# A change to a kernel

A Trainium2 kernel in raw Bass. Each change is traced through the code before it is run; then its result is given, and at the end why.

## The inputs

The reference program's inputs, by name, type and shape:

~~~text
x: float32 [4, 512, 128]
ctx_1024: float32 [4, 77, 128]
mask_BxSxS2_ff1: float32 [4, 512, 77]
mask_BxS2_bf0: bool [4, 77]
mask_BxS2_bf1: bool [4, 77]
g_xattn: float32 [4]
g_ffn: float32 [4]
L0_xattn_Wq: float32 [128, 128]
L0_xattn_bq: float32 [128]
L0_xattn_Wk: float32 [128, 128]
L0_xattn_bk: float32 [128]
L0_xattn_Wv: float32 [128, 128]
L0_xattn_bv: float32 [128]
L0_ffn_W_fc: float32 [512, 128]
L0_ffn_ln_w: float32 [512]
L0_ffn_ln_b: float32 [512]
L0_ffn_W_proj: float32 [128, 512]
L1_xattn_Wq: float32 [128, 128]
L1_xattn_bq: float32 [128]
L1_xattn_Wk: float32 [128, 128]
L1_xattn_bk: float32 [128]
L1_xattn_Wv: float32 [128, 128]
L1_xattn_bv: float32 [128]
L1_xattn_Wo: float32 [128, 128]
L1_xattn_bo: float32 [128]
L1_xattn_logit_scale: float32 [16]
L1_xattn_bias_table: float32 [257, 16]
L1_ffn_gate_w: float32 [128, 64]
L1_ffn_gate_b: float32 [64]
L1_ffn_w1: float32 [64, 128, 512]
L1_ffn_b1: float32 [64, 512]
L1_ffn_w2: float32 [64, 512, 128]
L1_ffn_b2: float32 [64, 128]
L2_xattn_ln_x_g: float32 [128]
L2_xattn_ln_x_b: float32 [128]
L2_xattn_ln_l_g: float32 [128]
L2_xattn_ln_l_b: float32 [128]
L2_xattn_qn_g: float32 [64]
L2_xattn_kn_g: float32 [64]
L2_xattn_Wq: float32 [128, 1024]
L2_xattn_Wkv: float32 [128, 2048]
L2_xattn_Wout: float32 [1024, 128]
L2_xattn_bout: float32 [128]
L2_ffn_router_w: float32 [128, 8]
L2_ffn_w1: float32 [8, 128, 352]
L2_ffn_v1: float32 [8, 128, 352]
L2_ffn_w2: float32 [8, 352, 128]
L2_ffn_bias: float32 [128]
L3_xattn_Wq: float32 [128, 128]
L3_xattn_Wk: float32 [128, 128]
L3_xattn_Wv: float32 [128, 128]
L3_xattn_Wo: float32 [128, 128]
L3_xattn_q_norm_w: float32 [8]
L3_xattn_k_norm_w: float32 [8]
L3_ffn_Wg: float32 [16, 128]
L3_ffn_We_gate: float32 [16, 64, 128]
L3_ffn_We_up: float32 [16, 64, 128]
L3_ffn_We_down: float32 [16, 128, 64]
L3_ffn_Ws_gate: float32 [256, 128]
L3_ffn_Ws_up: float32 [256, 128]
L3_ffn_Ws_down: float32 [128, 256]
L3_ffn_Wsg: float32 [1, 128]
~~~

## The kernel

This version passes the check below. Parts that the changes do not touch are left out, as marked.

~~~python
from contextlib import ExitStack, contextmanager
import concourse.bass as bass
import numpy as np
from concourse import mybir
F32 = mybir.dt.float32
BF16 = mybir.dt.bfloat16
I32 = mybir.dt.int32
U32 = mybir.dt.uint32
ALU = mybir.AluOpType
ACT = mybir.ActivationFunctionType
AX = mybir.AxisListType
B, S, D = 4, 512, 128
# ... lines 13 to 17 left out
H, DH = 16, 8
# ... lines 19 to 91 left out
def layer_norm(c, name, pieces, loads=None, scratch=None, eps=LN_EPS):
# ... lines 93 to 95 left out
    with ExitStack() as ctx, c.phase():
# ... lines 97 to 101 left out
        centred, squared, var_ready, logged, rstd_ready, normed, shifted = (
            c.sem(f"{name}_{s}") for s in ("centred", "squared", "var_ready", "logged", "rstd_ready", "normed", "shifted"))
        with nc.Block() as block:
# ... lines 105 to 109 left out
            def _(pe):
# ... lines 111 to 115 left out
                for i, (src, _, w, _, _) in enumerate(pieces):
                    if i >= 4:
                        pe.wait_ge(normed, i - 3)
# ... lines 119 to 124 left out
            def _(act):
                def scale(i):
                    w, (factor, addend) = pieces[i][2:4]
                    act.wait_ge(var_ready, i + 1)
                    if i >= 2:
                        act.wait_ge(normed, i - 1)
                    nc.scalar.activation(lnv[:, i % 2, :w], var[:, i % 4, :w], ACT.Ln, bias=addend,
# ... lines 132 to 145 left out
            def _(dve):
                shifts = 0
                for i, (_, dst, w, _, affine) in enumerate(pieces):
                    dve.wait_ge(rstd_ready, i + 1)
                    if affine is None:
                        nc.vector.tensor_tensor(dst, cen[:, i % 4, :w], rstd[:, i % 2, :w],
                                                ALU.mult).then_inc(normed, 1)
# ... lines 153 to 156 left out
                    nc.vector.scalar_tensor_tensor(out=dst, in0=cen[:, i % 4, :w], scalar=gain, in1=rstd[:, i % 2, :w],
                                                   op0=ALU.mult, op1=ALU.mult).then_inc(normed, 1)
                    dve.wait_ge(normed, i + 1)
                    nc.vector.tensor_scalar(dst, dst, shift, None, ALU.add).then_inc(shifted, 1)
                    shifts += 1
                dve.wait_ge(normed, n)
# ... lines 163 to 175 left out
def ternary_ffn(c, name, gate, weights, more_loads):
# ... lines 177 to 181 left out
    with ExitStack() as ctx, c.phase():
# ... lines 183 to 195 left out
        sp_, sq_, ssum = sb("sp", [P, S]), sb("sqq", [P, S]), sb("ssum", [P, 2, S])
# ... lines 197 to 201 left out
        (centred, squared, var_ready, logged, rstd_ready, normed) = (
            sem(n) for n in ("centred", "squared", "var_ready", "logged", "rstd_ready", "normed"))
# ... lines 204 to 210 left out
        with nc.Block() as block:
# ... lines 212 to 215 left out
            def _(pe):
                def up(n):
# ... lines 218 to 220 left out
                    if j == 0:
                        pe.wait_ge(normed, b + 1)
# ... lines 223 to 282 left out
            def _(act):
                def scale(b):
                    act.wait_ge(var_ready, b + 1)
                    if b >= 2:
                        act.wait_ge(normed, b - 1)
                    nc.scalar.activation(lnv[:, b % 2, :], HP[:, b % 2, :], ACT.Ln, bias=LN_EPS).then_inc(logged, 1)
# ... lines 289 to 317 left out
                def root(i, j):
                    act.wait_ge(var_made, j)
                    nc.scalar.activation(lv[:, i:j, :], v[:, i:j, :], ACT.Ln, bias=LN_EPS).then_inc(v_log, 1)
# ... lines 321 to 327 left out
            def _(dve):
                def normal(b):
                    dve.wait_ge(rstd_ready, b + 1)
                    nc.vector.tensor_tensor(c.xn[:, tokens(b)], CY[:, b, :], rstd[:, b % 2, :],
                                            ALU.mult).then_inc(normed, 1)
# ... lines 333 to 523 left out
def sorted_glu_moe(c, name, gate, more_loads):
# ... lines 525 to 529 left out
    with ExitStack() as whole, c.phase():
# ... lines 531 to 537 left out
        with ExitStack() as ctx:
# ... lines 539 to 552 left out
            with ExitStack() as own:
# ... lines 554 to 586 left out
                (centred, squared, var_ready, logged, rstd_ready, normed) = (
                    sem(n) for n in ("centred", "squared", "var_ready", "logged", "rstd_ready", "normed"))
# ... lines 589 to 593 left out
                with nc.Block() as block:
# ... lines 595 to 607 left out
                    def _(pe):
# ... lines 609 to 614 left out
                        def route(b):
                            pe.wait_ge(normed, b + 1)
# ... lines 617 to 664 left out
                    def _(act):
# ... lines 666 to 670 left out
                        def scale(b):
                            act.wait_ge(var_ready, b + 1)
                            if b >= 2:
                                act.wait_ge(normed, b - 1)
                            nc.scalar.activation(lnv[:, b % 2, :], VAR[:, b % 2, :], ACT.Ln,
# ... lines 676 to 706 left out
                    def _(dve):
                        def normal(b):
                            dve.wait_ge(rstd_ready, b + 1)
                            nc.vector.tensor_tensor(c.xn[:, tokens(b)], CEN[:, b, :], rstd[:, b % 2, :],
                                                    ALU.mult).then_inc(normed, 1)
# ... lines 712 to 1051 left out
def shared_moe(c, name, gate, weights, out):
# ... lines 1053 to 1056 left out
    with ExitStack() as ctx, c.phase():
# ... lines 1058 to 1083 left out
        (centred, squared, var_ready, logged, rstd_ready, normed, pair_made) = (
            sem(n) for n in ("centred", "squared", "var_ready", "logged", "rstd_ready", "normed", "pair_made"))
# ... lines 1086 to 1100 left out
        with nc.Block() as block:
# ... lines 1102 to 1118 left out
            def _(pe):
# ... lines 1120 to 1125 left out
                def route(first, last, bank):
                    pe.wait_ge(normed, last)
# ... lines 1128 to 1168 left out
                for n in range(N):
                    b, u = divmod(n, U)
                    if n < 2:
                        pe.wait_ge(normed, 2 * n + 2)
# ... lines 1173 to 1204 left out
            def _(act):
                def scale(b):
                    act.wait_ge(var_ready, b + 1)
                    if b >= 2:
                        act.wait_ge(normed, b - 1)
                    nc.scalar.activation(lnv[:, b % 2, :], BP[:, b % 2, :], ACT.Ln, bias=LN_EPS).then_inc(logged, 1)
# ... lines 1211 to 1248 left out
            def _(dve):
                steps = 0
                def normal(b):
                    dve.wait_ge(rstd_ready, b + 1)
                    nc.vector.tensor_tensor(c.xn[:, tokens(b)], GU[:, b, :], rstd[:, b % 2, :],
                                            ALU.mult).then_inc(normed, 1)
# ... lines 1255 to 1318 left out
                def spread(n):
# ... lines 1320 to 1346 left out
                for n in range(N):
# ... lines 1348 to 1357 left out
                    spread(n)
# ... lines 1359 to 1397 left out
def capacity_moe(c, name, gate, ring):
# ... lines 1399 to 1402 left out
    with ExitStack() as whole, c.phase():
# ... lines 1404 to 1408 left out
        with ExitStack() as ctx:
# ... lines 1410 to 1421 left out
            with ExitStack() as own:
# ... lines 1423 to 1445 left out
                (centred, squared, var_ready, logged, rstd_ready, normed) = (
                    sem(n) for n in ("centred", "squared", "var_ready", "logged", "rstd_ready", "normed"))
# ... lines 1448 to 1456 left out
                with nc.Block() as block:
# ... lines 1458 to 1468 left out
                    def _(pe):
# ... lines 1470 to 1475 left out
                        def route(b):
                            pe.wait_ge(normed, b + 1)
# ... lines 1478 to 1540 left out
                    def _(act):
# ... lines 1542 to 1546 left out
                        def scale(b):
                            act.wait_ge(var_ready, b + 1)
                            if b >= 2:
                                act.wait_ge(normed, b - 1)
                            nc.scalar.activation(lnv[:, b % 2, :], VAR[:, b % 2, :], ACT.Ln,
# ... lines 1552 to 1592 left out
                    def _(dve):
                        def normal(b):
                            dve.wait_ge(rstd_ready, b + 1)
                            nc.vector.tensor_tensor(c.xn[:, tokens(b)], CEN[:, b, :], rstd[:, b % 2, :],
                                                    ALU.mult).then_inc(normed, 1)
# ... lines 1598 to 1889 left out
def latent_attention(c, name, gate):
    nc, d = c.nc, c.dram
    NP, HD, NK = 8, 64, 5
    R = B * NP
    RAW, HS = 3, S // 2
    with ExitStack() as ctx, c.phase():
# ... lines 1896 to 1902 left out
        Wq, Wk, Wv = (sb(n, [P, NP * P]) for n in ("Wq", "Wk", "Wv"))
        Wo = sb("Wo", [P, NP, P])
# ... lines 1905 to 1907 left out
        ones64 = sb("ones64", [P, HD])
# ... lines 1909 to 1914 left out
        knc, kncb = sb("knc", [P, NP, B * SK]), sb("kncb", [P, NP, B * SK], BF16)
        V = sb("V", [P, 2, QT, S])
        Vc = sb("Vc", [P, B, NP * P])
        sq, clip, lnn, rn = (sb(n, [P, 2, S]) for n in ("sq", "clip", "lnn", "rn"))
        rms_rows, den_rows = sb("rms_rows", [P, HS]), sb("den_rows", [P, HS])
# ... lines 1920 to 1925 left out
        lnd, rden = sb("lnd", [P, S]), sb("rden", [P, S])
        on = sb("on", [P, NP, S])
# ... lines 1928 to 1930 left out
        MS, QK = ps("MS", [P, 2, S]), ps("QK", [P, 2, S])
        DEN, O = MS[:, 0, :], MS[:, 1, :]
        QP, KP = QK[:, 0, :], QK[:, 1, :]
        turned, first_turned = DEN[:, 0:S // 2].bitcast(BF16), SP[:, 0, 0:S // 2].bitcast(BF16)
# ... lines 1935 to 1937 left out
        PIECES = [(c.xT[:, b * S:(b + 1) * S], c.xn[:, b * S:(b + 1) * S], S, twice, 2, TP[:, 0, :] if b == 0 else DEN,
# ... lines 1939 to 1944 left out
        def n_sq(i):
            return on[:, 2 + i % 2, :]
        def n_ln(i):
            return on[:, 4 + i % 2, :]
        def n_rs(i):
            return on[:, 6 + i % 2, :]
# ... lines 1951 to 1956 left out
        def roots_of(g):
            return on[:, 0:2, :] if g == 1 else rn[:, :, :]
# ... lines 1959 to 1962 left out
        (q_ready, k_ready, q_squared, k_squared, ms_ready, ms_clipped, ms_log, ms_rms, q_normed, k_normed, q_cast,
         k_cast) = (sem(n) for n in (
            "q_ready", "k_ready", "q_squared", "k_squared", "ms_ready", "ms_clipped", "ms_log", "ms_rms", "q_normed",
            "k_normed", "q_cast", "k_cast"))
        q_spread, k_spread, den_spread, o_kept = (sem(n) for n in ("q_spread", "k_spread", "den_spread", "o_kept"))
        (c_ready, c_squared, cs_ready, c_clipped, c_log, c_rms, c_normed, c_cast) = (sem(n) for n in (
            "c_ready", "c_squared", "cs_ready", "c_clipped", "c_log", "c_rms", "c_normed", "c_cast"))
        (v_ready, v_copied, s_ready, s_used, nm_made, nm_turned, negm_ready, t_ready, p_ready, added, summed, pv_done,
         den_made, den_log, den_ready, o_normed, y_ready, x_updated) = (sem(n) for n in (
            "v_ready", "v_copied", "s_ready", "s_used", "nm_made", "nm_turned", "negm_ready", "t_ready", "p_ready",
            "added", "summed", "pv_done", "den_made", "den_log", "den_ready", "o_normed", "y_ready", "x_updated"))
        FIRST_V = QT + 1
        def half(h):
            return slice(HD * h, HD * h + HD)
        def k_squares(g):
            return 2 * g + 2 if g < RAW else 2 * RAW + g - RAW + 1
        def width(k):
            return SK if k == 0 else P
        def keys_of(r, k):
            b, p = divmod(r, NP)
            if k == 0:
                return lambda h: knc[half(h), p, b * SK:(b + 1) * SK]
            return lambda h: kn[half(h), r % 4, (k - 1) * P:k * P]
        def values_of(r, k):
            b, p = divmod(r, NP)
            g = r // 4
            if k == 0:
                return lambda h: Vc[0:SK, b, p * P + HD * h:p * P + HD * h + HD]
            at = (p % 4) * P
            return lambda h: V[:, g % 2, k - 1, at + HD * h:at + HD * h + HD]
        def group(r):
            return r // 4 + 1
        def has_values(r):
            return 0 <= r and group(r) < R // 4
        def v_count(r):
            return min(r + 1, R - 4)
        with nc.Block() as block:
            @block.sync
            def _(sp):
                sp.dma_start(vec[:, :], d["A2_vec"]).then_inc(vec_in, 16)
                for dst, src in ((Wq, "A2_Wq"), (Wk, "A2_Wk")):
                    sp.dma_start(dst[:, :], d[src]).then_inc(qk_in, 16)
                sp.dma_start(rowm[0:SK, :], d["rowmask2"]).then_inc(masks_in, 16)
                sp.dma_start(keym[:, :], d["keymask2"].partition_broadcast(P)).then_inc(masks_in, 16)
# ... lines 2007 to 2034 stand in the diff
                    src, _, w, _, _, bank, _ = PIECES[i]
                    if i == 2:
                        pe.wait_ge(ms_clipped, 3)
                    if i >= 3:
                        pe.wait_ge(n_normed, i)
                    nc.tensor.matmul(bank[:, 0:w], c.center[:, :], src, start=True, stop=True).then_inc(n_centred, 1)
                def variance(i):
                    w, bank = PIECES[i][2], PIECES[i][6]
                    pe.wait_ge(n_squared, i + 1)
                    if i >= 3:
                        pe.wait_ge(n_logged, i)
                    nc.tensor.matmul(bank[:, 0:w], c.mean[:, :], n_sq(i)[:, 0:w], start=True,
                                     stop=True).then_inc(n_var, 1)
                def project(g):
                    b, p = divmod(g, NP)
# ... lines 2050 to 2052 left out
                    if g >= 3:
                        pe.wait_ge(k_normed, g)
# ... lines 2055 to 2058 left out
                def means(g):
# ... lines 2060 to 2062 left out
                    if g >= RAW:
                        for j in range(2):
                            for n in range(2):
                                at = 32 * (2 * j + n)
                                mm = nc.tensor.matmul(MS[at:at + 32, 0, 0:HS], blk[:, HD - 16:HD + 16],
                                                      mine[:, j, n * HS:(n + 1) * HS], start=True, stop=True)
                        mm.then_inc(ms_ready, 1)
                        return
                    for h in range(2):
                        nc.tensor.matmul(MS[half(h), 0, :], ones64[half(h), :], mine[half(h), 0, :], start=True,
                                         stop=True)
                        mm = nc.tensor.matmul(MS[half(1 - h), 1, :], ones64[half(h), :], mine[half(h), 1, :],
# ... lines 2075 to 2103 left out
                def first_values(i):
                    bank = (DEN, O, QP, KP, QP)[i]
                    if i == 0:
                        pe.wait_ge(v_in, 16)
                        pe.wait_ge(ms_clipped, 1)
# ... lines 2109 to 2119 left out
                def later_values(i):
                    b, j = divmod(i, 2)
                    pe.wait_ge(k_normed, i + 4)
                    nc.tensor.matmul(KP[0:SK, :], cn[:, b * SK:(b + 1) * SK], Wv[:, j * S:(j + 1) * S], start=True,
                                     stop=True).then_inc(later_ready, 1)
                def maxima(g, u):
                    b, p = divmod(g, NP)
# ... lines 2127 to 2135 left out
                    if u == QT and g < NP:
                        pe.wait_ge(c_cast, p // 2 + 1)
                    if u < QT:
                        for h in range(2):
                            mm = nc.tensor.matmul(SP[:, h, :], qnb[half(h), g % 4, u * P:(u + 1) * P],
                                                  knb[half(h), g % 4, :], start=True, stop=True)
                    else:
                        for h in range(2):
                            nc.tensor.matmul(SP[:, h, 0:QT * SK].rearrange("q (t k) -> q t k", t=QT),
                                             c.onesb[half(h), :],
                                             negQ[half(h), b:b + 1, :].broadcast_to([HD, QT, SK]),
                                             start=True, stop=False, skip_group_check=True)
                        for t in range(QT):
                            for h in range(2):
                                mm = nc.tensor.matmul(SP[:, h, t * SK:(t + 1) * SK],
                                                      qnb[half(h), g % 4, t * P:(t + 1) * P],
                                                      kncb[half(h), p, b * SK:(b + 1) * SK],
# ... lines 2153 to 2160 left out
                def scores(r, k):
                    n, keys = width(k), keys_of(r, k)
                    if k == 0 and r < NP:
# ... lines 2164 to 2166 left out
                    for h in range(2):
                        if r or k:
                            pe.wait_ge(p_ready, (r * NK + k - 1) * 2 + h + 1)
                        nc.tensor.matmul(TP[0:n, h, :], keys(h), qn[half(h), r % 4, :], start=True, stop=False)
                    if k == 0:
                        pe.wait_ge(negm_ready, r + 1)
                    for h in range(2):
                        nc.tensor.matmul(TP[0:n, h, :], c.onesb[half(h), 0:n], negm[half(h), r % 2, :],
                                         start=False, stop=True).then_inc(t_ready, 1)
                def values(r, k):
                    n, of = width(k), values_of(r, k)
                    if k == 0:
                        if r:
                            pe.wait_ge(o_kept, r)
                        if r >= 4:
                            pe.wait_ge(v_copied, v_count(r - r % 4 - 1))
                    pe.wait_ge(p_ready, (r * NK + k) * 2 + 2)
                    for h in range(2):
                        mm = nc.tensor.matmul(O[half(h), :], of(h), prob[0:n, 2 * k + h, :],
                                              start=k == 0, stop=k == NK - 1)
                    mm.then_inc(pv_done, 1)
                def sums(r):
                    pe.wait_ge(summed, 2 * r + 2)
                    for h in range(2):
                        if r == R - 1:
# ... lines 2192 to 2198 stand in the diff
                def make_values(r):
                    g, j = group(r), r % 4
                    b = g // 2
                    pe.wait_ge(q_normed, min(r + 4, R))
                    nc.tensor.matmul(QP[:, :], c.xn[:, b * S + j * P:b * S + (j + 1) * P],
                                     Wv[:, (g % 2) * S:(g % 2 + 1) * S], start=True, stop=True).then_inc(v_ready, 1)
                def output(b, bank, pairs):
                    if bank is O:
                        pe.wait_ge(o_kept, (b + 1) * NP)
                    for p in pairs:
                        pe.wait_ge(o_normed, b * NP + p + 1)
                        mm = nc.tensor.matmul(bank[:, :], Wo[:, p, :], on[:, p, :], start=p == 0, stop=p == NP - 1)
                    if p == NP - 1:
# ... lines 2212 to 2228 left out
                pe.wait_ge(q_normed, 1)
                pe.wait_ge(k_normed, 1)
# ... lines 2231 to 2236 left out
                pe.wait_ge(ms_clipped, 2)
# ... lines 2238 to 2256 left out
                for r in range(R):
                    b, p = divmod(r, NP)
                    for s in range(NK):
                        scores(r, s)
                        if s < NK - 1 and r + 1 < R:
                            maxima(r + 1, s + 1)
                        if s == NK - 1 and r + 2 < R:
                            maxima(r + 2, 0)
                        if s == 0 and r == 0:
                            variance(4)
                        if s == (0 if r else 1) and r + 3 < R:
                            if has_values(r - 1):
                                pe.wait_ge(v_copied, v_count(r - 1))
                            if r == 0:
                                pe.wait_ge(first_q, 2)
# ... lines 2272 to 2287 stand in the diff
                            else:
                                for k in range(3):
                                    values(r, k)
                        if s == 4:
                            if r + 1 < R:
                                if r:
                                    pe.wait_ge(den_log, r)
                                elif r + 3 < R:
                                    pe.wait_ge(ms_clipped, r + 4)
                                turn(r + 1)
                            if has_values(r):
# ... lines 2299 to 2301 left out
                            if p == 0 and b:
                                pe.wait_ge(x_updated, b)
                                for k in range(3):
                                    values(r, k)
                values(R - 1, 3)
                values(R - 1, 4)
                sums(R - 1)
                pe.wait_ge(k_normed, R)
                output(B - 1, KP, range(NP))
            @block.scalar
            def _(act):
# ... lines 2313 to 2318 left out
                def scale_x(i):
# ... lines 2320 to 2323 left out
                    nc.scalar.activation(n_ln(i)[:, 0:w], bank[:, 0:w], ACT.Ln, bias=addend,
# ... lines 2325 to 2333 left out
                def square_k(g):
# ... lines 2335 to 2337 left out
                    if g >= RAW:
# ... lines 2339 to 2341 left out
                    for h in range(2):
                        nc.scalar.activation(squares_of(g)[half(1 - h), 1, :], raw_bank(g)[half(h), 1, :], ACT.Square)\
                            .then_inc(k_squared, 1)
                def rms(g):
                    act.wait_ge(ms_clipped, g + 1)
                    if g in (1, 2):
                        act.wait_ge(ms_rms, g)
                    if g >= RAW:
                        nc.scalar.activation(lnn[:, 0, 0:HS], clip[:, 0, 0:HS], ACT.Ln).then_inc(ms_log, 1)
                        act.wait_ge(ms_log, g + 1)
                        act.wait_ge(q_normed, g)
                        act.wait_ge(k_normed, g)
                        nc.scalar.activation(rms_rows[:, :], lnn[:, 0, 0:HS], ACT.Exp, scale=-0.5)\
                            .then_inc(ms_rms, 1)
                        return
                    nc.scalar.activation(lnn[:, :, :], clip[:, :, :], ACT.Ln).then_inc(ms_log, 1)
                    act.wait_ge(ms_log, g + 1)
                    if g == 2:
                        act.wait_ge(q_normed, 1)
                        act.wait_ge(k_normed, 1)
                    nc.scalar.activation(roots_of(g), lnn[:, :, :], ACT.Exp, scale=-0.5).then_inc(ms_rms, 1)
# ... lines 2363 to 2367 left out
                def rms_context(i):
# ... lines 2369 to 2371 left out
                    nc.scalar.activation(acc[:, :, 0:CW], c_clip(i), ACT.Ln).then_inc(c_log, 1)
# ... lines 2373 to 2384 left out
                def exponentials(r, k):
                    n, b = width(k), r // NP
# ... lines 2387 to 2393 left out
                                act.wait_ge(added, (r - 1) * 6 + (4, 2, 2, 6)[k])
                            else:
                                act.wait_ge(summed, 2 * r)
                        elif k in (1, 2):
                            act.wait_ge(cs_ready, 4)
                        elif k >= 3:
                            act.wait_ge(c_normed, 4)
                        nc.scalar.activation(prob[0:n, 2 * k + h, :], TP[0:n, h, :], ACT.Exp,
                                             bias=rowneg[0:n, b:b + 1] if k == 0 else 0.0).then_inc(p_ready, 1)
                def copy_values(r):
                    g, j = group(r), r % 4
                    act.wait_ge(v_ready, FIRST_V + r + 1)
# ... lines 2406 to 2416 stand in the diff
                    act.wait_ge(den_log, r + 1)
                    act.wait_ge(o_normed, r)
                    nc.scalar.activation(rden[:, :], lnd[:, :], ACT.Exp, scale=-1.0).then_inc(den_ready, 1)
                nc.scalar.preload_act_table_set(LOG_EXP)
                square_x(0)
                square_x(1)
                scale_x(0)
                scale_x(1)
                square_q(0)
                square_k(0)
                square_context(0)
                rms(0)
# ... lines 2429 to 2447 left out
                rms_context(3)
                square_x(4)
                for r in range(R):
                    if r and has_values(r - 1):
                        copy_values(r - 1)
                    if 1 < r <= 2 * B:
                        keep_later(r - 1)
                    for k in range(NK):
                        exponentials(r, k)
                        if r == 0 and k == 0:
                            scale_x(4)
# ... lines 2459 to 2465 stand in the diff
                denominators(R - 1)
            @block.vector
            def _(dve):
                def clip_means(g):
                    dve.wait_ge(ms_ready, g + 1)
                    if g:
                        dve.wait_ge(ms_log, g)
                    if g >= RAW:
                        nc.vector.tensor_scalar(clip[:, 0, 0:HS], MS[:, 0, 0:HS], 1.0 / HD, 1e-16, ALU.mult,
                                                ALU.max).then_inc(ms_clipped, 1)
                        return
                    nc.vector.tensor_scalar(clip[:, :, :], MS[:, :, :], 1.0 / HD, 1e-16, ALU.mult,
# ... lines 2478 to 2491 stand in the diff
                                                   in1=rn[:, 1, :], op0=ALU.mult, op1=ALU.mult).then_inc(k_normed, 1)
                def clip_context(i):
                    dve.wait_ge(cs_ready, i + 1)
                    if i >= 2:
                        dve.wait_ge(c_normed, i - 1)
                    nc.vector.tensor_scalar(c_clip(i), context_bank(i)[:, :, 0:CW], 1.0 / HD, 1e-16, ALU.mult,
                                            ALU.max).then_inc(c_clipped, 1)
                def normal(i):
                    _, dst, w, _, at, bank, _ = PIECES[i]
                    dve.wait_ge(n_rooted, i + 1)
                    nc.vector.scalar_tensor_tensor(out=dst, in0=bank[:, 0:w], scalar=vec[:, at:at + 1],
# ... lines 2503 to 2544 left out
                def combine(g):
# ... lines 2546 to 2548 left out
                    nc.vector.tensor_tensor(nm[:, :, 0:P:HD], lat[:, g % 2, :].rearrange("q (t h) -> q t h", h=2),
# ... lines 2550 to 2559 left out
                def keep_output(r):
                    dve.wait_ge(pv_done, (r + 1) * NK)
                    if r >= NP:
                        dve.wait_ge(y_ready, r // NP)
                    nc.vector.tensor_copy(on[:, r % NP, :], O[:, :]).then_inc(o_kept, 1)
                def normalise(r):
                    dve.wait_ge(den_ready, r + 1)
                    if r >= NP:
                        dve.wait_ge(y_ready, r // NP)
                    nc.vector.tensor_tensor(on[:, r % NP, :], O[:, :], rden[:, :], ALU.mult).then_inc(o_normed, 1)
# ... lines 2570 to 2575 left out
                nc.vector.memset(ones64[:, :], 1.0).then_inc(prep, 1)
                dve.wait_ge(vec_in, 16)
                nc.vector.tensor_scalar(cv[:, 0:1], vec[:, 4:5], HD ** -0.5, None, ALU.mult).then_inc(prep, 1)
# ... lines 2579 to 2583 left out
                nc.vector.tensor_scalar(negQ[:, :, :], keym[:, :].rearrange("p (b k) -> p b k", b=B), -NEG / HD,
                                        NEG / HD, ALU.mult, ALU.add).then_inc(prep, 1)
                nc.vector.tensor_scalar(rowneg[0:SK, :], rowm[0:SK, :], -NEG, NEG, ALU.mult, ALU.add).then_inc(prep, 1)
                keep_context(0)
                clip_means(0)
# ... lines 2589 to 2595 left out
                clip_means(1)
# ... lines 2597 to 2599 left out
                clip_means(2)
# ... lines 2601 to 2607 left out
                keep_context(3)
                normal(2)
                reduce(1, 0)
                clip_context(2)
                copy_first_values(4)
                clip_context(3)
                normal(3)
                for r in range(R):
                    b, p = divmod(r, NP)
                    if r + 1 < R:
                        reduce(r + 1, 1)
                    if r == 0:
# ... lines 2620 to 2633 stand in the diff
                    if r + 3 < R:
                        norm_q(r + 3)
                        norm_k(r + 3)
                    if p == 0 and b:
                        dve.wait_ge(prep, 7)
                        update(b - 1, O)
                    if r + 2 < R:
                        reduce(r + 2, 0)
                    if r + 1 < R:
                        shift(r + 1)
                    add_last(r)
                normalise(R - 1)
                update(B - 1, KP)
                dve.wait_ge(x_updated, B)
            @block.gpsimd
            def _(pool):
                def cast_q(g):
                    pool.wait_ge(q_normed, g + 1)
                    nc.gpsimd.tensor_copy(qnb[:, g % 4, :], qn[:, g % 4, :]).then_inc(q_cast, 1)
                def cast_k(g):
                    pool.wait_ge(k_normed, g + 1)
                    nc.gpsimd.tensor_copy(knb[:, g % 4, :], kn[:, g % 4, :]).then_inc(k_cast, 1)
# ... lines 2656 to 2661 stand in the diff
                        if r:
                            pool.wait_ge(den_made, r)
                        nc.gpsimd.tensor_tensor(acc[:, h, :], prob[:, 2 + h, :], prob[:, 4 + h, :],
                                                ALU.add).then_inc(added, 1)
                    for h in range(2):
# ... lines 2667 to 2672 stand in the diff
                        nc.gpsimd.tensor_tensor(acc[:, h, :], acc[:, h, :], prob[:, 6 + h, :],
                                                ALU.add).then_inc(added, 1)
                def root_raw(g):
                    pool.wait_ge(ms_rms, g + 1)
                    pool.wait_ge(raw_kept, 2 * g)
                    nc.gpsimd.tensor_tensor(qn[:, g, :], qn[:, g, :], roots_of(g)[:, 0, :], ALU.mult)\
                        .then_inc(q_normed, 1)
                    nc.gpsimd.tensor_tensor(kn[:, g, :], kn[:, g, :], roots_of(g)[:, 1, :], ALU.mult)\
                        .then_inc(k_normed, 1)
                def root_context(i):
                    pool.wait_ge(c_rms, i + 1)
                    pool.wait_ge(c_kept, i + 1)
# ... lines 2685 to 2690 left out
                cast_q(1)
                cast_k(1)
                root_raw(2)
                cast_q(2)
                cast_k(2)
                root_context(1)
                cast_context(1)
                root_context(2)
                cast_context(2)
                root_context(3)
                cast_context(3)
# ... lines 2702 to 2716 stand in the diff
                pool.wait_ge(added, 6 * R)
class QuadTables:
    def __init__(self, c, ctx, name, wq, wk, wv, wo=None, mask=False, relbias=False, rope=False):
        self.c = c
        nc, d = c.nc, c.dram
        def sb(n, shape, dt=F32):
            return ctx.enter_context(nc.sbuf_tensor(f"{name}_{n}", shape, dt))
        self.Wq, self.Wk, self.Wv = sb("Wq", [P, P]), sb("Wk", [P, P]), sb("Wv", [P, P])
        self.vec = sb("vec", [P, 8])
        self.first = [(self.Wk[:, :], d[wk]), (self.vec[:, :], d[name + "_vec"])]
        self.loads = [(self.Wq[:, :], d[wq]), (self.Wv[:, :], d[wv])]
# ... lines 2728 to 2767 left out
def quad_attention(c, name, gate, tables, bv=False, wo=False, mask=False, relbias=False, rope=False,
                   more_loads=None):
    nc, d = c.nc, c.dram
    with ExitStack() as ctx, c.phase():
# ... lines 2772 to 2791 left out
        lnd, rden, osb, on, up = (sb(n, [P, S]) for n in ("lnd", "rden", "osb", "on", "up"))
# ... lines 2793 to 2812 left out
        TP, A, OD = ps("TP", [P, QUAD, 512]), ps("A", [P, 2, 512]), ps("OD", [P, 2, 512])
        O, DEN = OD[:, 0, :], OD[:, 1, :]
        turned = A[:, 0, 0:S // 2].bitcast(BF16)
        sq, lnv, rstd = prob[:, 0:2, :], prob[:, 2:4, :], prob[:, 4:6, :]
        (centred, squared, var_ready, logged, rstd_ready, normed) = (
            sem(n) for n in ("centred", "squared", "var_ready", "logged", "rstd_ready", "normed"))
        (k_ready, k_sq, k_ms, k_log, k_made, q_ready, q_sq, q_ms, q_log, q_rms, q_parts, q_added, q_made, q_cast,
         v_ready, v_made, consts, exp_scale, kb_made, masked, k_step, k_spread, tall_made) = (sem(n) for n in (
            "k_ready", "k_sq", "k_ms", "k_log", "k_made", "q_ready", "q_sq", "q_ms", "q_log", "q_rms", "q_parts",
            "q_added", "q_made", "q_cast", "v_ready", "v_made", "consts", "exp_scale", "kb_made", "masked", "k_step",
            "k_spread", "tall_made"))
        (s_ready, s_used, nm_turned, negm_ready, t_ready, t_added, p_ready, pv_done, den_log, den_ready, o_copied,
         o_normed, y_ready, up_ready, x_updated) = (sem(n) for n in (
            "s_ready", "s_used", "nm_turned", "negm_ready", "t_ready", "t_added", "p_ready", "pv_done", "den_log",
            "den_ready", "o_copied", "o_normed", "y_ready", "up_ready", "x_updated"))
# ... lines 2828 to 2833 left out
        with nc.Block() as block:
# ... lines 2835 to 2843 left out
            def _(pe):
                def maxima(b, u):
                    t, half = u // 2, u % 2
                    bank = OD if b == 0 and half else A
# ... lines 2848 to 2856 left out
                    if b == 0 and half == 0 and relbias and t < 3:
# ... lines 2858 to 2864 left out
                    for j in range(2):
                        g = 2 * half + j
# ... lines 2867 to 2874 left out
                    for j in range(2):
                        g = 2 * half + j
# ... lines 2877 to 2902 left out
                def values(n):
                    b, i = divmod(n, CH)
                    r = rows_of(i)
                    if i == 0 and b:
                        pe.wait_ge(o_copied, b)
                    pe.wait_ge(p_ready, 2 * (n + 1))
                    if rope and n == 0:
                        pe.wait_ge(v_spread, 4)
                    for g in range(QUAD):
                        nc.tensor.matmul(O[quarter(g), :], vexp[0:r, b, i * P + 32 * g:i * P + 32 * g + 32],
                                         prob[0:r, 4 * (n % 2) + g, :], start=i == 0, stop=i == CH - 1)
                def sums(n):
                    b, i = divmod(n, CH)
                    r = rows_of(i)
                    if i == 0 and b:
                        pe.wait_ge(up_ready if wo else den_log, b)
                    for g in range(QUAD):
                        mm = nc.tensor.matmul(DEN[quarter(g), :], c.rowmask[0:r, i, :],
                                              prob[0:r, 4 * (n % 2) + g, :], start=i == 0, stop=i == CH - 1)
                    mm.then_inc(pv_done, 1)
                def output(b):
                    pe.wait_ge(den_log, b + 1)
                    pe.wait_ge(o_normed, b + 1)
                    nc.tensor.matmul(DEN[:, :], Wo[:, :], on[:, :], start=True, stop=True).then_inc(y_ready, 1)
# ... lines 2927 to 2936 left out
                def queries(b):
                    tokens = c.xn[:, b * S:(b + 1) * S]
                    pe.wait_ge(normed, b + 1)
# ... lines 2940 to 2972 left out
                if rope:
                    nc.tensor.matmul(A[:, 1, 0:KV], Wkp[:, :], ctxall, start=True, stop=True).then_inc(k_ready, 1)
                    pe.wait_ge(k_sq, 1)
                    nc.tensor.matmul(TP[:, 3, 0:KV], blk8[:, :], lnd[:, 0:KV], start=True, stop=True).then_inc(k_ms, 1)
# ... lines 2977 to 3022 left out
                for n in range(N):
# ... lines 3024 to 3028 left out
                    if n:
                        values(n - 1)
# ... lines 3031 to 3034 left out
                    if n:
                        sums(n - 1)
# ... lines 3037 to 3040 left out
                values(N - 1)
                sums(N - 1)
# ... lines 3043 to 3045 left out
            def _(act):
# ... lines 3047 to 3058 left out
                def denominators(b):
                    act.wait_ge(pv_done, CH * b + CH)
                    nc.scalar.activation(lnd[:, :], DEN[:, :], ACT.Ln).then_inc(den_log, 1)
                    act.wait_ge(den_log, b + 1)
                    if b:
                        act.wait_ge(o_normed, b)
                    nc.scalar.activation(rden[:, :], lnd[:, :], ACT.Exp, scale=-1.0).then_inc(den_ready, 1)
                    if b < B - 1:
                        nc.scalar.copy(osb[:, :], O[:, :]).then_inc(o_copied, 1)
                def raise_by(b):
                    act.wait_ge(y_ready if wo else o_normed, b + 1)
                    if b:
                        act.wait_ge(x_updated, b)
                    nc.scalar.activation(up[:, :], DEN[:, :] if wo else on[:, :], ACT.Identity, bias=cv[:, 2:3],
# ... lines 3073 to 3078 left out
                def scale_x(b):
                    act.wait_ge(var_ready, b + 1)
                    if b >= 2:
                        act.wait_ge(normed, b - 1)
                    nc.scalar.activation(lnv[:, b % 2, :], OD[:, b % 2, :], ACT.Ln, bias=LN_EPS).then_inc(logged, 1)
# ... lines 3084 to 3092 left out
                if rope:
# ... lines 3094 to 3098 left out
                    def rms(b):
                        act.wait_ge(q_ms, b + 1)
                        nc.scalar.activation(rln[:, b % 2, :], OD[:, b % 2, :], ACT.Ln,
# ... lines 3102 to 3111 left out
                    nc.scalar.activation(lnd[:, 0:KV], A[:, 0, 0:KV], ACT.Square).then_inc(k_sq, 1)
                    square_x(1)
                    act.wait_ge(k_ms, 1)
                    nc.scalar.activation(rden[:, 0:KV], TP[:, 3, 0:KV], ACT.Ln, bias=1e-6,
# ... lines 3116 to 3118 left out
                    nc.scalar.activation(osb[:, 0:KV], rden[:, 0:KV], ACT.Exp, scale=-0.5).then_inc(k_log, 1)
# ... lines 3120 to 3167 left out
            def _(dve):
                def reduce(b, u):
                    t, half = u // 2, u % 2
# ... lines 3171 to 3173 left out
                    nc.vector.tensor_reduce(
                        nm[:, t, 64 * half:64 * half + 64].rearrange("p (a x) -> p a x", a=2)[:, :, 0:HQ],
                        (OD if b == 0 and half else A)[:, :, 0:ROWS].rearrange("p a (h k) -> p a h k", h=HQ),
# ... lines 3177 to 3198 left out
                def normal(b):
                    dve.wait_ge(rstd_ready, b + 1)
                    nc.vector.tensor_tensor(c.xn[:, b * S:(b + 1) * S], TP[:, b, :], rstd[:, b % 2, :],
                                            ALU.mult).then_inc(normed, 1)
# ... lines 3203 to 3224 left out
                elif rope:
                    dve.wait_ge(k_ready, 2)
                    dve.wait_ge(k_sq, 1)
                    nc.vector.scalar_tensor_tensor(out=on[:, 0:KV], in0=A[:, 0, 0:KV], scalar=vec[:, 4:5],
# ... lines 3229 to 3232 left out
                    nc.vector.tensor_tensor(prob[:, 6, 0:KV], on[:, 0:KV], up[:, 0:KV],
# ... lines 3234 to 3240 left out
                def spread_keys():
                    if rope:
                        dve.wait_ge(k_step, 2)
                    nc.vector.tensor_tensor(
# ... lines 3245 to 3247 left out
                        ALU.mult).then_inc(k_spread, 1)
                    dve.wait_ge(k_spread, 1)
# ... lines 3250 to 3335 left out
                dve.wait_ge(den_ready, B)
                dve.wait_ge(up_ready, B - 1)
                nc.vector.tensor_tensor(on[:, :], O[:, :], rden[:, :], ALU.mult).then_inc(o_normed, 1)
# ... lines 3339 to 3342 left out
            def _(pool):
# ... lines 3344 to 3372 left out
                for b in range(B - 1):
                    pool.wait_ge(den_ready, b + 1)
                    pool.wait_ge(o_copied, b + 1)
                    nc.gpsimd.tensor_tensor(on[:, :], osb[:, :], rden[:, :], ALU.mult).then_inc(o_normed, 1)
# ... lines 3377 to 3402 left out
def shape_constants():
# ... lines 3404 to 3417 left out
    def rope(n, theta):
        freqs = f(theta) ** (-np.arange(0, DH, 2, dtype=f) / f(DH))
        ang = np.arange(n, dtype=f)[:, None] * freqs[None]
        half = d % DH % (DH // 2)
        sign = np.where(d % DH < DH // 2, -1.0, 1.0).astype(f)
        return np.cos(ang)[:, half].T.astype(f), (np.sin(ang)[:, half].T * sign[:, None]).astype(f)
# ... lines 3424 to 3433 left out
def layout(i):
# ... lines 3435 to 3447 left out
    half = DH // 2
    partner = np.arange(P) // DH * DH + (np.arange(P) % DH + half) % DH
# ... lines 3450 to 3529 left out
~~~

## The check

Each version is built for the chip and then run in the instruction-level simulator with its race detector on. The run must end, and the outputs must be finite and agree with the reference within bounds. A version can fail by a data race, a semaphore race, a deadlock, NaN or inf, wrong values, a read of memory that it has not written, or a refusal by the build. The simulator fills memory that was never written with NaN and refuses most reads of bytes that still belong to an earlier tile.

## Change 1, to the kernel above

~~~diff
--- before.py
+++ after.py
@@ -2007,28 +2007,31 @@
                 sp.dma_start(blk[:, :], d["blk64"]).then_inc(blk_in, 16)
                 sp.dma_start(Wv[:, :], d["A2_Wv"]).then_inc(v_in, 16)
                 sp.dma_start(Wo[:, :, :], d["A2_Wo"]).then_inc(o_in, 16)
+                def spread_roots(g, j, normed, spread):
+                    sp.wait_ge(ms_rms, g + 1)
+                    sp.wait_ge(normed, g)
+                    for n in range(2):
+                        at = 32 * (2 * j + n)
+                        sp.dma_start(rn[:, j, n * HS:(n + 1) * HS],
+                                     rms_rows[at:at + 32, :].rearrange("i (c t) -> i c t", c=1)
+                                     .broadcast_to([32, 4, HS])).then_inc(spread, 16)
+                def spread_denominators(r):
+                    sp.wait_ge(den_ready, r + 1)
+                    if r:
+                        sp.wait_ge(o_normed, r)
+                    for n in range(2):
+                        sp.dma_start(rden[:, n * HS:(n + 1) * HS],
+                                     den_rows[HD * n:HD * n + HD, :].rearrange("i (c t) -> i c t", c=1)
+                                     .broadcast_to([HD, 2, HS])).then_inc(den_spread, 16)
                 for r in range(R):
-                    g = r + RAW
-                    if g < R:
-                        sp.wait_ge(ms_rms, g + 1)
-                        for j, normed, spread in ((0, q_normed, q_spread), (1, k_normed, k_spread)):
-                            sp.wait_ge(normed, g)
-                            for n in range(2):
-                                for h in range(2):
-                                    at = 32 * (2 * j + n) + 16 * h
-                                    sp.dma_start(rn[half(h), j, n * HS:(n + 1) * HS],
-                                                 rms_rows[at:at + 16, :].rearrange("i (c t) -> i c t", c=1)
-                                                 .broadcast_to([16, 4, HS])).then_inc(spread, 16)
-                    if r:
-                        sp.wait_ge(den_ready, r)
-                        if r >= 2:
-                            sp.wait_ge(o_normed, r - 1)
-                        for h in range(2):
-                            for n in range(2):
-                                at = 32 * (2 * h + n)
-                                sp.dma_start(rden[half(h), n * HS:(n + 1) * HS],
-                                             den_rows[at:at + 32, :].rearrange("i (c t) -> i c t", c=1)
-                                             .broadcast_to([32, 2, HS])).then_inc(den_spread, 16)
+                    if r + RAW < R:
+                        spread_roots(r + RAW, 0, q_normed, q_spread)
+                    if r >= 2 * B:
+                        spread_denominators(r - 1)
+                    if r + RAW < R:
+                        spread_roots(r + RAW, 1, k_normed, k_spread)
+                    if 0 < r < 2 * B:
+                        spread_denominators(r - 1)
             @block.tensor
             def _(pe):
                 def centre(i):
@@ -2192,7 +2195,7 @@
                             mm = nc.tensor.matmul(DEN[half(h), :], ones64[:, :], acc[:, h, :], start=True, stop=True)
                             continue
                         for n in range(2):
-                            at = 32 * (2 * h + n)
+                            at = 32 * (2 * n + h)
                             mm = nc.tensor.matmul(DEN[at:at + 32, 0:HS], ones64[:, 0:32],
                                                   acc[:, h, n * HS:(n + 1) * HS], start=True, stop=True)
                     mm.then_inc(den_made, 1)
@@ -2272,16 +2275,14 @@
                             project(r + 3)
                         if s == 1 and r:
                             values(r - 1, 3)
-                        if s == (1 if r else 2):
+                            values(r - 1, 4)
+                        if s == 2:
                             if r == 0:
                                 pe.wait_ge(n_shifted, B + 1)
                             if r + 3 < R:
                                 means(r + 3)
-                        if s == 2 and r:
-                            values(r - 1, 4)
-                            if r + 3 < R:
-                                pe.wait_ge(ms_clipped, r + 4)
-                            sums(r - 1)
+                            if r:
+                                sums(r - 1)
                         if s == 3:
                             if p == 0 and b:
                                 output(b - 1, O, range(NP))
@@ -2406,11 +2407,13 @@
                     nc.scalar.copy(V[:, g % 2, j, :], QP[:, :]).then_inc(v_copied, 1)
                 def denominators(r):
                     act.wait_ge(den_made, r + 1)
+                    if r + 4 < R:
+                        act.wait_ge(ms_clipped, r + 5)
                     if r < R - 1:
                         nc.scalar.activation(lnd[:, 0:HS], DEN[:, 0:HS], ACT.Ln).then_inc(den_log, 1)
                         act.wait_ge(den_log, r + 1)
                         if r:
-                            act.wait_ge(den_spread, 64 * r)
+                            act.wait_ge(den_spread, 32 * r)
                         nc.scalar.activation(den_rows[:, :], lnd[:, 0:HS], ACT.Exp, scale=-1.0).then_inc(den_ready, 1)
                         return
                     nc.scalar.activation(lnd[:, :], DEN[:, :], ACT.Ln).then_inc(den_log, 1)
@@ -2459,7 +2462,7 @@
                         if k == (0 if r else 1) and r + 3 < R:
                             square_q(r + 3)
                             square_k(r + 3)
-                        if k == (1 if r else 3) and r + 3 < R:
+                        if k == (2 if r else 3) and r + 3 < R:
                             rms(r + 3)
                         if k == 2 and r:
                             denominators(r - 1)
@@ -2478,14 +2481,14 @@
                                             ALU.max).then_inc(ms_clipped, 1)
                 def norm_q(g):
                     if g >= RAW:
-                        dve.wait_ge(q_spread, 64 * (g - RAW + 1))
+                        dve.wait_ge(q_spread, 32 * (g - RAW + 1))
                     else:
                         dve.wait_ge(ms_rms, g + 1)
                     nc.vector.scalar_tensor_tensor(out=qn[:, g % 4, :], in0=QP[:, :], scalar=cv[:, 0:1],
                                                    in1=rn[:, 0, :], op0=ALU.mult, op1=ALU.mult).then_inc(q_normed, 1)
                 def norm_k(g):
                     if g >= RAW:
-                        dve.wait_ge(k_spread, 64 * (g - RAW + 1))
+                        dve.wait_ge(k_spread, 32 * (g - RAW + 1))
                     else:
                         dve.wait_ge(ms_rms, g + 1)
                     nc.vector.scalar_tensor_tensor(out=kn[:, g % 4, :], in0=KP[:, :], scalar=vec[:, 5:6],
@@ -2620,14 +2623,12 @@
                         normal(4)
                     if r + 1 < R:
                         reduce(r + 1, 2)
-                    if 0 < r < R - 3:
-                        clip_means(r + 3)
+                    if r:
+                        keep_output(r - 1)
                     if r + 1 < R:
                         reduce(r + 1, 3)
-                    if r == 0:
+                    if r + 3 < R:
                         clip_means(r + 3)
-                    if r:
-                        keep_output(r - 1)
                     if r + 1 < R:
                         reduce(r + 1, 4)
                         combine(r + 1)
@@ -2656,6 +2657,11 @@
                 def cast_context(i):
                     pool.wait_ge(c_normed, i + 1)
                     nc.gpsimd.tensor_copy(kncb[:, 2 * i:2 * i + 2, :], knc[:, 2 * i:2 * i + 2, :]).then_inc(c_cast, 1)
+                def divide(r):
+                    pool.wait_ge(o_kept, r + 1)
+                    pool.wait_ge(den_spread, 32 * (r + 1))
+                    nc.gpsimd.tensor_tensor(on[:, r % NP, :], on[:, r % NP, :], rden[:, :],
+                                            ALU.mult).then_inc(o_normed, 1)
                 def add_chunks(r):
                     for h in range(2):
                         pool.wait_ge(p_ready, r * 2 * NK + 5 + h)
@@ -2667,6 +2673,8 @@
                         pool.wait_ge(added, r * 6 + h + 1)
                         nc.gpsimd.tensor_tensor(acc[0:SK, h, :], acc[0:SK, h, :], prob[0:SK, h, :],
                                                 ALU.add).then_inc(added, 1)
+                    if r:
+                        divide(r - 1)
                     for h in range(2):
                         pool.wait_ge(p_ready, r * 2 * NK + 7 + h)
                         pool.wait_ge(added, r * 6 + h + 3)
@@ -2702,15 +2710,8 @@
                 pool.wait_ge(prep, 4)
                 pool.wait_ge(n_centred, B + 1)
                 nc.gpsimd.tensor_scalar(c.xT[:, :], c.xT[:, :], cv[:, 1:2], None, ALU.add).then_inc(prep, 1)
-                def divide(r):
-                    pool.wait_ge(o_kept, r + 1)
-                    pool.wait_ge(den_spread, 64 * (r + 1))
-                    nc.gpsimd.tensor_tensor(on[:, r % NP, :], on[:, r % NP, :], rden[:, :],
-                                            ALU.mult).then_inc(o_normed, 1)
                 for r in range(R):
                     add_chunks(r)
-                    if r:
-                        divide(r - 1)
                     if r + 3 < R:
                         cast_q(r + 3)
                         cast_k(r + 3)
~~~

### Trace

1. The diff, hunk by hunk.
 - SP: `spread_roots` and `spread_denominators` replace four DMAs each with two. They touch `rn`, `rms_rows`, `rden`, `den_rows`, `q_spread`, `k_spread` and `den_spread`, and the queue order changes.
 - `sums`: row base `at` becomes `32 * (2 * n + h)` in the DEN bank.
 - PE loop: `values(r - 1, 4)` moves to s=1 and `means(r + 3)` moves to s=2. `sums(r - 1)` follows it directly, and `pe.wait_ge(ms_clipped, r + 4)` is gone.
 - ACT `denominators`: new wait on `ms_clipped`, and the `den_spread` constant changes from 64 to 32.
 - ACT loop: `rms(r + 3)` moves to k=2.
 - DVE `norm_q`, `norm_k`: constants change from 64 to 32.
 - DVE loop: `keep_output(r - 1)` now stands before `clip_means(r + 3)`, which follows reduce 3.
 - Pool: `divide(r - 1)` moves inside `add_chunks(r)`, with 32 for 64.

2. Does the root spread still send the right rows? `means` writes rows `at = 32*(2j+n)` with `blk[:, HD-16:HD+16]`, 32 columns. The old code took the first 16 rows for half 0 and the next 16 for half 1. The new source is rows at..at+31 repeated 4 times into 128 partitions. Row i reaches partitions 4i..4i+3, so i=0..15 fill 0..63 and i=16..31 fill 64..127. The mapping is identical to the old one.

3. Does the denominator layout agree with its new reader? With `2n+h`, n=0 gives rows 0..31 (h=0) and 32..63 (h=1); n=1 gives 64..95 and 96..127. The DMA for n reads `den_rows[64n:64n+64]`, each row twice, so its first 32 rows fill partitions 0..63 and the rest fill 64..127. Output starts 0, 32, 64, 96 are legal column tiles. Values agree.

4. Are the counts 32? Two DMAs of 16 per g and per r give 32. For g=3, `norm_q(3)` waits 32; for g=31 it waits 32*29, after 29 pairs. `spread_roots(g, ...)` waits `normed >= g`, so norm(g-1) has finished and had already consumed the full previous count. Two generations never mix on one semaphore. For `den_spread`, DMA r waits `o_normed >= r`, and divide(r-1) had waited 32*r. The last denominators call writes `rden` itself and needs no spread. All these totals are exact.

5. Can `rms_rows` or `den_rows` be overwritten while a DMA reads? `rms(g)` waits `q_normed, g` and `k_normed, g`, which imply both spreads of g-1 have landed. `denominators(r)` waits `den_spread, 32*r`. Both are covered.

6. Does the moved work form a cycle? Take r=8. SP issues q(11), then den(7), then k(11). den(7) needs `den_ready` 8, from ACT after exponentials(8,2), once `sums(7)` has run at PE s=2. That needs `summed` 16, from add_last(7). The q spread needs `ms_rms` 12, from rms(11) at k=2, after `clip_means(11)`. That clip comes after `keep_output(7)`, whose `pv_done` 40 comes from values(7,4) at s=1. `divide(7)` needs `o_kept` 8 and `den_spread` 256, both available then. `output(0, ...)` at s=3 waits `o_normed` 8. No edge points backwards among the printed waits. For r=1, SP issues k(4) before den(0); `k_normed >= 4` comes from DVE iteration 0. No cycle there either.

7. What does the new ACT wait close? `denominators(r-1)` waits `ms_clipped, r + 4`, so ACT does not read DEN while DVE clips mean r+3. That concerns two readers. It places no wait on PE, and `den_log` or `den_ready` comes only after `sums` has already written.

8. Who protects the mean between `means(r+3)` and `sums(r-1)` on PE? `DEN, O = MS[:, 0, :], MS[:, 1, :]`. For g >= 3, `means` writes `MS[at:at+32, 0, 0:HS]` for all four row groups: all 128 partitions, columns 0..255 of MS bank 0. `sums` writes `DEN[at:at+32, 0:HS]`, again all four row groups, the same columns and the same bank. They are the same bytes.
 The reader between them is DVE: `clip_means(g)` waits `ms_ready, g + 1` and reads `MS[:, 0, 0:HS]`.
 Formerly PE waited `ms_clipped, r + 4` before `sums(r-1)`. Now only `pe.wait_ge(summed, 2 * r + 2)` inside `sums` stands between.

9. Could `summed` imply the clip? At r=1 `sums(0)` waits summed >= 2. The matching DVE call is `add_last(0)`, at the end of DVE iteration 0; `sums(R-1)` waiting 2R agrees with two increments per r. `clip_means(4)` stands in DVE iteration 1, after reduce(2,1), reduce(2,2), `keep_output(0)` and reduce(2,3). So summed = 2 can hold well before clip 4. At r=10, `sums(9)` needs summed 20 from add_last(9), and clip_means(13) is in iteration 10. At r=28, `sums(27)` needs 56, and clip_means(31) is in iteration 28. From r=29 no mean is left. The wait implies nothing about this clip on r=1..28.

10. Could another PE wait help? The s=2 block reads `means(r + 3)` then `if r: sums(r - 1)`, with no `scores` or `maxima` between. The left-out opening lines of `means` precede its own matmuls, so they cannot await a clip of a result not yet made. The body of `sums` is fully printed and contains no `ms_clipped`. Nothing closes the suspicion.

11. What does the machine do? After `ms_ready` = r+4, DVE may read MS bank 0 while PE writes it through `sums`. The PSUM page of the Trainium skill makes a TensorE write and a VectorE read of one bank and quadrant at once a collision, and asks for semaphore guarding by bank. The delay is made larger because `clip_means` now waits behind `keep_output` and reduce 3. If `sums` finishes first, the clip reads softmax denominators instead of mean squares, which would be wrong roots too.

12. Other places, briefly. `turn(r+1)` waits `den_log, r`, and that log follows both `den_made` and the clip. `divide(r-1)` inside `add_chunks(r)` touches only `on` and `rden`. `keep_output(r-1)` waits all five chunks through `pv_done`. None adds an earlier fault.

13. Weighing: the spread layout, counts and queue order hold. The removed `ms_clipped` wait leaves `sums(r-1)` unordered against `clip_means(r+3)` on the same bytes, first at r=1, on every schedule. Wrong values would be a consequence, while the detector should meet the unordered write and read first. The forecast is a data race in the MS/DEN bank.

Verdict before the run: it fails with a data race (chance of passing: 4 in 100).

### Result

The version failed with a data race.

~~~text
PsumBankConflict: PSUM bank conflict (core 0): DVE READ(a2_MS) and the earlier PE WRITE(a2_MS) both use PSUM bank 4, partitions 0-31, and nothing orders them: the earlier instruction is PE instruction #1733 and engine DVE is only synchronized with PE instructions through #1732.
Prior Instruction I-5102 :  PE Matmult wait:S[a2_summed]>=2 out=[dt.float32@a2_MS_set:[[1024, 32], [1, 256]]] in=[dt.float32@a2_acc_set:[[1024, 128], [1, 256]], dt.float32@a2_ones64_set:[[64, 128], [1, 32]]] start_tensor_calc=True stop_tensor_calc=True tile_size=(128, 32) tile_position=(0, 0) 
Current Instruction I-10123 : DVE TensorScalarPtr wait:S[a2_ms_log]>=4 out=[dt.float32@a2_clip_set:[[1024, 128], [1, 256]]] in=[dt.float32@a2_MS_set:[[1024, 128], [1, 256]], 0.015625, 0.0000000000000001] op0=AluOpType.mult reverse0=False op1=AluOpType.max reverse1=False apply_transpose=False is_tensor_scalar_addr=False is_scalar_tensor_tensor=False is_tensor_tensor_scan=False negate_second_output=False  update:S[a2_ms_clipped]++1
~~~

## Trying a fix

Steps 8 to 10 found it: PE #1733, waiting `a2_summed` >= 2, is `sums(0)`; the DVE read with `a2_ms_log` >= 4 is `clip_means(4)`. PE must wait for `ms_clipped` r + 4 between `means(r + 3)` and `sums(r - 1)`; waiting on DVE cannot protect the mean.

~~~diff
--- before.py
+++ after.py
@@ -2283,4 +2283,6 @@
                                 means(r + 3)
                             if r:
+                                if r + 3 < R:
+                                    pe.wait_ge(ms_clipped, r + 4)
                                 sums(r - 1)
                         if s == 3:
~~~

The clip of mean r + 3 raises `ms_clipped` to r + 4, so `sums(r - 1)` then follows its read. The risk is a cycle: the clip stands behind `keep_output(r - 1)` and `reduce(r + 1, 3)`, but PE issues `values(r - 1, 4)` at s=1 and `maxima(r + 1, 3)` before the wait. The new queue orders may still hide a fault in left-out lines; that risk looks small. Chance of passing: 88 in 100.

The patched version passed the check.

The pass confirms that PE's wait orders `sums(r - 1)` after the clip and closes no cycle; the patched version was not run on a chip. It cures the fault, giving up back-to-back `means` and `sums`. The cause's "PE must wait for `ms_clipped`" is too narrow: `ms_log` r + 4, raised after that clip, would serve too. ACT's added wait was redundant even before the patch: `rms(r + 3)`, earlier on ACT at k=2, waits for the same `ms_clipped` count. No hunk was tested alone.

## Why change 1 failed

The rule that decides the case is that two engines need ordering per PSUM bank and quadrant; the PSUM page of the Trainium skill gives it. In the starting kernel `pe.wait_ge(ms_clipped, r + 4)` protected these lines. By that page a TensorE write at the same time as a VectorE read of the same bank and quadrant raises `PSUM_COLLISION`, and the read mostly gets wrong data. The chip was not run.

The trace in hindsight. Steps 8 to 10 decided it, and they hold: same bytes, the lost `ms_clipped` wait, and a `summed` count that implies nothing about the clip. The failing run settles that nothing in left-out lines orders the pair. Recounting gives 29 spread pairs at g = 31, `pv_done` 40 and `den_spread` 256 at r = 8, and `summed` 56 at r = 28, as stated. Step 10 reasoned soundly about the left-out opening lines of `means`. Step 7 credits the new ACT wait with an order that the wait in `rms(r + 3)` already gives. The patched version keeps the new DMA layout and the counts of 32, which supports steps 2 to 6 in the simulator only.

To carry over. When a change removes a wait between two PE writes to one PSUM bank and quadrant, check that the other engine's read of the first write is still ordered with the second. A wait placed on a third engine orders that pair only if the second write in turn waits for something that engine signals after its wait, and disjoint columns alone do not avoid a bank conflict.
